# A change to a kernel

A Trainium2 kernel in Tile for eight cores. Each change is traced through the code before it is run; then its result is given, and at the end why.

## The inputs

From the reference program:

~~~python
kernel_name = 'mk_conv_preact_d2_conv_nchw32_5022cd'
~~~

The reference program's inputs, by name, type and shape, before any split over the cores:

~~~text
x: bfloat16 [16, 32, 256, 256]
L0_conv_weight: bfloat16 [32, 32, 64, 64]
L0_conv_bias: bfloat16 [32, 1, 1]
L1_conv_weight: bfloat16 [32, 32, 3, 3]
L1_conv_gamma: bfloat16 [32]
L1_conv_beta: bfloat16 [32]
L1_conv_running_mean: bfloat16 [32]
L1_conv_running_var: bfloat16 [32]
~~~

## The kernel

This version passes the check below.

~~~python
import numpy as np
import concourse.bass as bass
from concourse import mybir
from concourse.libnrt import (
    PhysicalAddress,
    get_dma_mask_from_physical,
    logical_to_physical_core_id,
)
F16 = mybir.dt.float16
BF = mybir.dt.bfloat16
F32 = mybir.dt.float32
ACT = mybir.ActivationFunctionType
ALU = mybir.AluOpType
AX = mybir.AxisListType
G8 = [list(range(8))]
RING = 10
def input_shard_spec():
    return {}
def _tables():
    n = 256
    ang = 2.0 * np.pi / n
    def cos(k):
        k = np.asarray(k) % n
        q = np.round(np.cos(ang * k) * 2.0**40) / 2.0**40
        return q
    def sin(k):
        return cos(np.asarray(k) - 64)
    f = 96 + np.arange(64)
    h = np.arange(128)
    a = np.zeros((128, 2, 128))
    for t in range(2):
        a[:, t, :64] = cos(np.outer(h + 128 * t, f))
        a[:, t, 64:] = sin(np.outer(h + 128 * t, f))
    a[:, :, 96] = 1.0
    b = np.zeros((128, 2, 2, 128))
    for t in range(2):
        c, s = cos(np.outer(h + 128 * t, f)), sin(np.outer(h + 128 * t, f))
        b[:, 0, t, :64], b[:, 0, t, 64:] = c, s
        b[:, 1, t, :64], b[:, 1, t, 64:] = -s, c
    b /= 16.0
    p = np.arange(64)
    fu = 96 + 8 * ((p % 32) // 4) + 4 * (p // 32) + p % 4
    row = (np.arange(256) - 9) % 256
    d = np.stack([cos(np.outer(fu, row)), sin(np.outer(fu, row))], axis=1) / 16.0
    w = np.arange(256)
    c, s = cos(np.outer(f, w)), sin(np.outer(f, w))
    e = np.concatenate([c + s, c - s], axis=0) / 16.0
    return (x.astype(np.float16) for x in (a, b, d, e))
def kernel(tc, ins, outs):
    nc = tc.nc
    x, wt_in = ins["x"], ins["L0_conv_weight"]
    out = outs[0]
    ta, tb, td, te = _tables()
    ch = np.arange(128) % 32
    gmask = (ch[:, None] // 2 == np.arange(16)[None, :]).astype(np.float32)
    pairm = 0.5 * (np.arange(32)[:, None] // 2 == ch[None, :] // 2).astype(np.float32)
    ta_d = nc.inline_tensor(ta, name="tab_a")
    tb_d = nc.inline_tensor(tb, name="tab_b")
    td_d = nc.inline_tensor(td, name="tab_d")
    te_d = nc.inline_tensor(te, name="tab_e")
    id_d = nc.inline_tensor(np.eye(128, dtype=np.float32), name="tab_id")
    gm_d = nc.inline_tensor(gmask, name="tab_gm")
    rep_d = nc.inline_tensor((np.arange(32)[:, None] == ch[None, :]).astype(np.float16), name="tab_rep")
    pm_d = nc.inline_tensor(pairm, name="tab_pm")
    with (
        tc.sbuf_pool(name="const", bufs=1) as cp,
        tc.sbuf_pool(name="work", bufs=1) as wp,
        tc.psum_pool(name="ps", bufs=1) as pp,
    ):
        A = cp.tile([128, 2, 128], F16, name="A")
        B = cp.tile([128, 2, 2, 128], F16, name="B")
        D = cp.tile([64, 2, 256], F16, name="D")
        E = cp.tile([128, 256], F16, name="E")
        idf = cp.tile([128, 128], F32, name="idf")
        idb = cp.tile([128, 128], BF, name="idb")
        gm = cp.tile([128, 16], F32, name="gm")
        pm = cp.tile([32, 128], F32, name="pm")
        ones = cp.tile([128, 128], F32, name="ones")
        rep = cp.tile([32, 128], F16, name="rep")
        tiny = cp.tile([128, 1], F32, name="tiny")
        nc.scalar.dma_start(out=A[:], in_=ta_d[:])
        nc.scalar.dma_start(out=idf[:], in_=id_d[:])
        nc.vector.memset(ones[:], 1.0)
        nc.scalar.activation(tiny[:], ones[:, 0:1], ACT.Sqrt)
        land = [[cp.tile([128, 4, 8 * 256], BF, name=f"land{d}{h}") for h in range(2)] for d in range(2)]
        W = cp.tile([128, 32, 256], BF, name="W")
        XM = cp.tile([128, 2, 8, 2, 128], F16, name="XM")
        SA = cp.tile([128, RING, 258], BF, name="SA")
        SB = cp.tile([128, RING, 258], BF, name="SB")
        for eo in range(2):
            nc.gpsimd.memset(XM[64 * eo : 64 * eo + 32, 1], 0.0)
            nc.gpsimd.memset(XM[64 * eo + 32 : 64 * eo + 64, 0], 0.0)
        for S in (SA, SB):
            nc.gpsimd.memset(S[:, :, 0:1], 0.0)
            nc.gpsimd.memset(S[:, :, 257:258], 0.0)
        gate = [None]
        def set_gate():
            gate[0] = nc.cur_bb.bb.instructions[-1].name
        def hold(inst):
            tc.add_manual_dep(
                inst.ins, gate[0],
                mybir.DependencyInfo(mybir.DependencyClass.Sync, mybir.DependencyReason.DATA),
                reason="loads behind the exchange",
            )
        xh_tiles = {}
        pid_s = nc.sync.partition_id()
        xb = [x[bass.ds(pid_s + 8 * b, 1)] for b in range(2)]
        prm = cp.tile([32, 5 + 288], BF, name="prm")
        def load_xh(b, k, held=False):
            t = wp.tile([128, 8, 256], BF, name="xh", tag="x4", bufs=9)
            ld = nc.sync.dma_start(
                out=t[:],
                in_=xb[b][:, 4 * k : 4 * k + 4].rearrange("o c (t p) w -> p (o c t) w", p=128),
            )
            if held:
                hold(ld)
            xh_tiles[b, k] = t
        raw = land[1][1][:].rearrange("p a (o m) -> p (a o) m", m=256)
        def load_w():
            def src(r, n):
                return wt_in[:, :, bass.ds(r, n), :].rearrange("i o u v -> i o (u v)")
            nc.sync.dma_start(out=raw[96:128], in_=src(57 - pid_s * 8, 4))
            nc.sync.dma_start(out=raw[64:96, :, 0:192], in_=src(61 - pid_s * 8, 3))
            nc.sync.dma_start(out=raw[64:96, :, 192:256], in_=src((64 - pid_s * 8) % 64, 1))
            for par in range(2):
                nc.sync.dma_start(out=W[32 * par : 32 * par + 32], in_=src(pid_s * 8 + 4 * par, 4))
        def flip_w():
            rv = raw[64:128].rearrange("p o (u v) -> p o u v", v=64)
            wv = W[64:128].rearrange("p o (u v) -> p o u v", v=64)
            nc.vector.tensor_copy(wv[:, :, :, 0], rv[:, :, ::-1, 0])
            for uu in range(4):
                nc.vector.tensor_copy(wv[:, :, uu, 1:64], rv[:, :, 3 - uu, 63:0:-1])
        def load_rows(t, b, g0, n):
            xr = xb[b].rearrange("o c (g r) w -> r (o c) g w", r=4)
            for q in range(1, 4):
                nc.sync.dma_start(out=t[32 * q : 32 * q + 32], in_=xr[q - 1][:, g0 : g0 + n])
            if g0 == 0:
                nc.sync.dma_start(out=t[0:32, 1:n], in_=xr[3][:, 0 : n - 1])
                nc.sync.dma_start(out=t[0:32, 0:1], in_=xr[3][:, 63:64])
            else:
                nc.sync.dma_start(out=t[0:32], in_=xr[3][:, g0 - 1 : g0 + n - 1])
        xa = {}
        def load_xw(b, us):
            t = wp.tile([128, 2, 256], BF, name="xw", tag="xw", bufs=2)
            load_rows(t, b, 62 if us < 0 else 0, 2)
            xa[b, us] = t
        def load_xa(b, c):
            t = wp.tile([128, 8, 256], BF, name="xa", tag="x4", bufs=9)
            load_rows(t, b, 8 * c, 8)
            xa[b, c] = t
        names = ["L0_conv_bias", "L1_conv_gamma", "L1_conv_beta", "L1_conv_running_mean", "L1_conv_running_var"]
        def load_params():
            nc.scalar.dma_start(out=gm[:], in_=gm_d[:])
            nc.scalar.dma_start(out=B[:], in_=tb_d[:])
            with nc.allow_non_contiguous_dma(reason="small parameter loads"):
                for j, nm in enumerate(names):
                    ap = ins[nm][:]
                    ap = ap.rearrange("c a b -> c (a b)") if len(ap.shape) == 3 else ap.unsqueeze(1)
                    nc.gpsimd.dma_start(out=prm[:, j : j + 1], in_=ap)
                nc.gpsimd.dma_start(
                    out=prm[:, 5:].rearrange("i (o k) -> i o k", k=9),
                    in_=ins["L1_conv_weight"].rearrange("o i a b -> i o (a b)"),
                )
            nc.gpsimd.dma_start(out=pm[:], in_=pm_d[:])
            nc.gpsimd.dma_start(out=rep[:], in_=rep_d[:])
            nc.gpsimd.dma_start(out=D[:], in_=td_d[:])
            nc.gpsimd.dma_start(out=E[:], in_=te_d[:])
        vf = cp.tile([128, 5], F32, name="vf")
        sh = cp.tile([128, 6], F32, name="sh")
        bias, gam, bet, mu, var_ = (vf[:, j : j + 1] for j in range(5))
        t0, inv, svec, nS, bs, bd = (sh[:, j : j + 1] for j in range(6))
        sg = cp.tile([128, 9, 32], F32, name="sg")
        ws = cp.tile([128, 9, 32], F16, name="ws")
        LW = cp.tile([128, 6, 3, 32], F16, name="LW")
        def prep_params():
            v = nc.vector
            nc.gpsimd.memset(LW[:], 0.0)
            v.tensor_copy(idb[:], idf[:])
            pps = pp.tile([128, 293], F32, name="pps", tag="g", bufs=1)
            nc.tensor.matmul(pps[:], rep[:], prm[:], start=True, stop=True)
            v.tensor_copy(vf[:], pps[:, 0:5])
            v.tensor_scalar(
                sg[:], pps[:, 5:].rearrange("p (o k) -> p k o", k=9), 0.0, 2.0, ALU.is_ge, ALU.mult
            )
            v.tensor_scalar(t0, var_, 1e-5, None, ALU.add)
            nc.scalar.activation(t0, t0, ACT.Sqrt)
            v.reciprocal(t0, t0)
            v.tensor_tensor(inv, t0, gam, ALU.mult)
            v.tensor_tensor(t0, mu, inv, ALU.mult)
            v.tensor_tensor(svec, bet, t0, ALU.subtract)
            v.tensor_scalar(nS, svec, -1.0, 0.0, ALU.mult, ALU.add)
            v.tensor_tensor(bs, bias, svec, ALU.add)
            dg = cp.tile([32, 32], F32, name="dg")
            v.tensor_scalar(dg[:], idf[0:32, 0:32], sh[0:32, 1:2], None, ALU.mult)
            ips = pp.tile([128, 33], F32, name="ips", tag="g", bufs=1)
            nc.tensor.matmul(ips[:, 0:32], ones[0:32, :], dg[:], start=True, stop=True)
            nc.tensor.matmul(ips[:, 32:33], pm[:], vf[0:32, 0:1], start=True, stop=True)
            v.tensor_tensor(bd, bias, ips[:, 32:33], ALU.subtract)
            v.scalar_tensor_tensor(
                ws[:], sg[:], -1.0, ips[:, 0:32].unsqueeze(1).to_broadcast([128, 9, 32]), ALU.add, ALU.mult
            )
        def prep_weights():
            taps = [
                {3: 0, 0: 1, 1: 2},
                {0: 0, 1: 1, 2: 2},
                {1: 0, 2: 1, 3: 2},
                {2: 0, 3: 1, 0: 2},
                {1: 1, 2: 2},
                {3: 0, 0: 1},
            ]
            for v, m in enumerate(taps):
                for q, kh in m.items():
                    nc.vector.tensor_copy(
                        LW[32 * q : 32 * q + 32, v], ws[32 * q : 32 * q + 32, 3 * kh : 3 * kh + 3]
                    )
        Tt, Pt, sts = {}, {}, {}
        SQ = {0: ["ad", "pd", "ad", "pd", "ad", "pd", "pd", "pp"], 1: ["pp"] * 8}
        def stage1(b, k):
            if k == 0:
                Tt[b] = wp.tile([128, 2, 128, 32], F16, name="T", tag="T", bufs=1)
                Pt[b] = wp.tile([128, 2, 16], F32, name="P", tag="P", bufs=2)
            T, P = Tt[b], Pt[b]
            xt = xh_tiles[b, k]
            tp, gr = [], {}
            for e, sq in enumerate(SQ[b][k]):
                g = 2 * k + e
                if sq == "d":
                    junk = wp.tile([128, 1024], BF, name="junk", tag="x1s", bufs=3)
                    xs = xt[:, 4 * e : 4 * e + 4, :].rearrange("p a w -> p (a w)")
                    nc.vector.scalar_tensor_tensor(
                        junk[:], xs, 1.0, xs, ALU.mult, ALU.mult, accum_out=P[:, 1, g : g + 1]
                    )
            for e, sq in enumerate(SQ[b][k]):
                g = 2 * k + e
                tps = pp.tile([128, 2, 2, 128], F32, name="tps", tag="a", bufs=3)
                blks = [
                    (im, w, t, xt[:, 2 * (2 * e + im) + t, 128 * w : 128 * w + 128])
                    for im in range(2) for w in range(2) for t in range(2)
                ]
                for im, w, t, blk in blks:
                    nc.tensor.matmul(tps[:, im, w, :], blk, A[:, t, :], start=t == 0, stop=t == 1)
                if sq == "p":
                    gram = pp.tile([128, 128], F32, name="gram", tag="g", bufs=1)
                    for n, (_, _, _, blk) in enumerate(blks):
                        nc.tensor.matmul(gram[:], blk, blk, start=n == 0, stop=n == 7)
                nc.scalar.activation(
                    T[:, :, :, 2 * g : 2 * g + 2].rearrange("p w u i -> p i w u"),
                    tps[:], ACT.Copy, scale=1.0 / 16.0,
                )
                if sq == "a":
                    junk = wp.tile([128, 1024], BF, name="junk", tag="x1s", bufs=3)
                    xs = xt[:, 4 * e : 4 * e + 4, :].rearrange("p a w -> p (a w)")
                    nc.scalar.activation(junk[:], xs, ACT.Square, accum_out=P[:, 1, g : g + 1])
                if sq == "p":
                    junk = wp.tile([128, 128], F32, name="junk", tag="junk", bufs=1)
                    nc.vector.scalar_tensor_tensor(
                        junk[:], gram[:], 1.0, idf[:], ALU.mult, ALU.mult, accum_out=P[:, 1, g : g + 1]
                    )
                nc.vector.tensor_reduce(P[:, 0, g : g + 1], tps[:, :, :, 96], AX.XY, ALU.add)
        def stats(b):
            P = Pt[b]
            junk = wp.tile([128, 128], F32, name="junk", tag="junk", bufs=1)
            jf = junk[:, 0:16]
            sps = pp.tile([128, 2, 16], F32, name="sps", tag="g", bufs=1)
            nc.tensor.matmul(
                sps[:].rearrange("p a g -> p (a g)"), ones[:], P[:].rearrange("p a g -> p (a g)"),
                start=True, stop=True,
            )
            st = wp.tile([128, 6], F32, name="st", tag="st", bufs=2)
            for s in range(2):
                nc.vector.scalar_tensor_tensor(
                    jf, sps[:, s, :], 1.0 / 131072.0, gm[:], ALU.mult, ALU.mult, accum_out=st[:, s : s + 1]
                )
            nc.vector.tensor_tensor(st[:, 2:3], st[:, 0:1], st[:, 0:1], ALU.mult)
            nc.vector.tensor_tensor(st[:, 3:4], st[:, 1:2], st[:, 2:3], ALU.subtract)
            nc.vector.tensor_scalar(st[:, 3:4], st[:, 3:4], 0.0, 1e-5, ALU.max, ALU.add)
            nc.scalar.activation(st[:, 4:5], st[:, 3:4], ACT.Sqrt)
            nc.vector.reciprocal(st[:, 4:5], st[:, 4:5])
            sts[b] = st
        def sign_bias(b):
            st = sts[b]
            nc.vector.tensor_tensor(st[:, 5:6], bd, st[:, 0:1], ALU.subtract)
        def stage2(b):
            T = Tt[b]
            Fq = wp.tile([128, 8, 2, 2, 64], F16, name="Fq", tag="FM", bufs=1)
            def part(t):
                fps = pp.tile([128, 2, 2, 128], F32, name="fps", tag="a", bufs=3)
                for s2 in range(2):
                    for j in range(2):
                        us = [8 * (2 * t + s2) + 2 * cg + j for cg in range(4)]
                        terms = [(0, 0), (0, 1), (1, 0), (1, 1)]
                        for n, (cs, w) in enumerate(terms):
                            for cg in range(4):
                                u = us[cg]
                                last = 1 if u == 32 else 3
                                if n > last:
                                    continue
                                nc.tensor.matmul(
                                    fps[32 * cg : 32 * cg + 32, s2, j, :],
                                    T[:, w, 64 * cs + u, :], B[:, cs, w, :],
                                    start=n == 0, stop=n == last,
                                    tile_position=(0, 32 * cg),
                                )
                return fps
            def evac(t, fps):
                rstd = sts[b][:, 4:5]
                for s2 in range(2):
                    o = Fq[:, 2 * t + s2].rearrange("p e j v -> p j e v")
                    i = fps[:, s2].rearrange("p j (e v) -> p j e v", v=64)
                    if s2:
                        nc.scalar.activation(o, i, ACT.Identity, scale=rstd)
                    else:
                        nc.vector.tensor_scalar(o, i, rstd, None, ALU.mult)
            stats(b)
            fps0 = part(0)
            fps1 = part(1)
            evac(0, fps0)
            fps2 = part(2)
            evac(1, fps1)
            fps3 = part(3)
            evac(2, fps2)
            evac(3, fps3)
            return Fq
        def a2a_in(cc, sem, Fq):
            n = 0
            for par in range(2):
                for eo in range(2):
                    p0 = 64 * eo + 32 * par
                    n += cc.remote_dma_broadcast_einops(
                        XM[p0 : p0 + 32, par],
                        Fq[64 * par : 64 * par + 64, :, eo].rearrange("p s j v -> p s (j v)"),
                        remote_sem=sem, rearrange="R (c i) S m -> S i R c m", sizes={"c": 2},
                    )
            return n
        mps = {}
        def mix_banks(b):
            for k in range(4):
                mps[k] = pp.tile([128, 16, 32], F32, name="mps", tag="xc"[k // 2], bufs=2)
                nc.vector.memset(mps[k][:], 0.0)
        def mix(b):
            M = wp.tile([128, 4, 16, 32], F16, name="M", tag="FM", bufs=1)
            XMv = XM[:].rearrange("p a r c m -> p (a r) c m")
            for k in range(4):
                for v4 in range(16):
                    for vq in range(4):
                        v = 16 * vq + v4
                        nc.tensor.matmul(
                            mps[k][32 * vq : 32 * vq + 16, v4, :],
                            XMv[:, :, k // 2, 64 * (k % 2) + v], W[:, :, 64 * k + v],
                            start=True, stop=True, tile_position=(0, 32 * vq),
                        )
                if k % 2:
                    nc.scalar.activation(M[:, k], mps[k][:], ACT.Copy)
                else:
                    nc.vector.tensor_copy(M[:, k], mps[k][:])
            return M
        def a2a_out(cc, sem, M, Tin):
            n = 0
            for vq in range(4):
                n += cc.remote_dma_broadcast_einops(
                    Tin[:, vq, :],
                    M[32 * vq : 32 * vq + 16].rearrange("p k v o -> p k (v o)"),
                    remote_sem=sem, rearrange="R (p S) k m -> S (p R k) m", sizes={"p": 2, "k": 4},
                )
            return n
        Tvs, Gs = {}, {}
        def untangle(b, Tin):
            Tv = wp.tile([64, 32, 64], F16, name="Tv", tag="FM", bufs=1)
            for vq in range(4):
                o = Tv[:, :, 16 * vq : 16 * vq + 16].rearrange("p o v -> p v o")
                i = Tin[:, vq].rearrange("p (v o) -> p v o", o=32)
                if vq % 2:
                    nc.scalar.activation(o, i, ACT.Copy)
                else:
                    nc.vector.tensor_copy(o, i)
            Tvs[b] = Tv
            Gs[b] = wp.tile([128, 256, 32], F16, name="G", tag="T" if b else "G", bufs=1)
        def inverse1(b, half):
            Tv, G = Tvs[b], Gs[b]
            hs = slice(128 * half, 128 * half + 128)
            for o4 in range(8):
                gps = pp.tile([128, 4, 128], F32, name="gps", tag="a", bufs=3)
                for oi in range(4):
                    for cs in range(2):
                        nc.tensor.matmul(
                            gps[64 * cs : 64 * cs + 64, oi, :], Tv[:, 4 * o4 + oi, :], D[:, cs, hs],
                            start=True, stop=True, tile_position=(0, 64 * cs),
                        )
                dst = G[:, hs, 4 * o4 : 4 * o4 + 4].rearrange("p h c -> p c h")
                if o4 % 2:
                    nc.scalar.activation(dst, gps[:], ACT.Copy)
                else:
                    nc.vector.tensor_copy(dst, gps[:])
        x1s_t = {}
        def sign_unit(b, us):
            st, G = sts[b], Gs[b]
            pos = 2 * (us + 1) % RING
            ur = us % 32
            if us < 0:
                xt = xa[b, -1][:]
            elif us == 32:
                xt = xa[b, 32][:]
            else:
                xt = xa[b, us // 4][:, 2 * (us % 4) : 2 * (us % 4) + 2, :]
            xps = pp.tile([128, 2, 256], F32, name="xps", tag="x", bufs=2)
            nc.tensor.matmul(xps[:], idb[:], xt, start=True, stop=False, skip_group_check=True)
            for s in range(2):
                g = (2 * ur + s + 2) % 64
                nc.tensor.matmul(
                    xps[:, s, :], G[:, 4 * g : 4 * g + 4, :].rearrange("p h c -> p (h c)"), E[:],
                    start=False, stop=True, skip_group_check=True,
                )
            nc.scalar.activation(SA[:, pos : pos + 2, 1:257], xps[:], ACT.Sign, bias=st[:, 5:6])
            if 0 <= us < 32:
                x1s = wp.tile([128, 2, 256], F32, name="x1s", tag="x1s", bufs=3)
                nc.scalar.activation(x1s[:], xps[:], ACT.Identity, bias=bs)
                x1s_t[b, us] = x1s
            nc.vector.tensor_copy(SB[64:128, pos : pos + 2, 1:257], SA[64:128, pos : pos + 2, 1:257])
            if pos == 0:
                nc.vector.tensor_copy(SB[0:64, RING - 1, 1:257], SA[0:64, 0, 1:257])
                nc.vector.tensor_copy(SB[0:64, 0, 1:257], SA[0:64, 1, 1:257])
            else:
                nc.vector.tensor_copy(SB[0:64, pos - 1 : pos + 1, 1:257], SA[0:64, pos : pos + 2, 1:257])
        def conv_unit(b, u, ost, so):
            pos = 2 * (u + 1) % RING
            prv = (pos - 1) % RING
            cps = pp.tile([128, 2, 256], F32, name="cps", tag="c", bufs=2)
            def mm(qo, var, kw, rhs, dst, start, stop):
                nc.tensor.matmul(
                    dst, LW[:, var, kw, :], rhs, start=start, stop=stop, tile_position=(0, 32 * qo),
                )
            jobs = []
            for qo in range(4):
                o = cps[32 * qo : 32 * qo + 32]
                if qo in (1, 2):
                    parts = [(qo, SA, pos, 2, o)]
                    if qo == 1 and u == 0:
                        parts = [(4, SA, pos, 1, o[:, 0:1]), (1, SA, pos + 1, 1, o[:, 1:2])]
                elif qo == 3:
                    parts = [(3, SB, pos, 2, o)]
                else:
                    if u == 0:
                        parts = [(5, SB, prv, 1, o[:, 0:1]), (0, SB, pos, 1, o[:, 1:2])]
                    elif pos == 0:
                        parts = [(0, SB, prv, 1, o[:, 0:1]), (0, SB, pos, 1, o[:, 1:2])]
                    else:
                        parts = [(0, SB, prv, 2, o)]
                seq = []
                for var, S, p0, n, dst in parts:
                    for kw in range(3):
                        seq.append((qo, var, kw, S[:, p0 : p0 + n, kw : kw + 256], dst, kw == 0, kw == 2))
                jobs.append(seq)
            for i in range(max(map(len, jobs))):
                for seq in jobs:
                    if i < len(seq):
                        mm(*seq[i])
            nc.vector.scalar_tensor_tensor(
                ost[:, so : so + 2, :], cps[:], nS, x1s_t.pop((b, u))[:], ALU.max, ALU.add
            )
        def store(src, r0, n, b, g0, q):
            orow = out[8 * b + r0 : 8 * b + r0 + n].rearrange("b c (g r) w -> r (b c) g w", r=4)
            src = src.rearrange("p (g w) -> p g w", w=256)
            g1 = g0 + src.shape[1]
            if q:
                nc.sync.dma_start(out=orow[q - 1][:, g0:g1], in_=src)
            elif g0 == 0:
                nc.sync.dma_start(out=orow[3][:, 0 : g1 - 1], in_=src[:, 1:])
                nc.sync.dma_start(out=orow[3][:, 63:64], in_=src[:, 0:1])
            else:
                nc.sync.dma_start(out=orow[3][:, g0 - 1 : g1 - 1], in_=src)
        ARRIVE = [(1, 2, 3), (4, 5, 6, 7)]
        def arms():
            for arm in tc.SwitchCoreId([mybir.EngineType.Pool], n=128):
                rank = arm.logical % 8
                base = arm.logical - rank
                ids = [logical_to_physical_core_id(base + r, arm.node_id_4) for r in range(8)]
                phys = [PhysicalAddress.from_phys(i, node_id=arm.node_id_4) for i in ids]
                if rank:
                    masks = {rank: get_dma_mask_from_physical(ids[rank], ids[0])}
                else:
                    masks = [get_dma_mask_from_physical(i, ids[0]) for i in ids]
                yield rank, phys, masks
        def ship(cc, k, b, g0, n, ost):
            flat = ost[:, 0:n].rearrange("p g w -> p (g w)")
            wide = slice(0, 256 * n)
            arrived, credit = cc.sems[4 * (k % 2) :][:2], cc.sems[4 * (k % 2) + 2 :][:2]
            def own():
                for q in range(4):
                    store(flat[32 * q : 32 * q + 32], 0, 1, b, g0, q)
            if k == 0:
                with tc.If(pid_s < 1):
                    own()
            for rank, phys, masks in arms():
                for h, grp in enumerate(ARRIVE):
                    L = land[k % 2][h]
                    if rank == 0:
                        if k >= 2:
                            for r in grp:
                                cc.remote_sem_update(
                                    credit[h], pid=phys[r].pnc, routing_id=phys[r].rid,
                                    dma_engine_mask=1 << (masks[r].bit_length() - 1), release=[L[:]],
                                )
                        else:
                            cc.wait_entry_barrier(synchronizes=[L[:]])
                        cc.wait_inc(
                            arrived[h], 4 * sum(bin(masks[r]).count("1") for r in grp), acquire=[L[:]]
                        )
                    elif rank in grp:
                        if k >= 2:
                            cc.wait_inc(credit[h], 1, block_collective=True)
                        p0 = 32 * (rank % 4)
                        for q in range(4):
                            cc.remote_dma(
                                L[p0 : p0 + 32, q, wide], flat[32 * q : 32 * q + 32],
                                remote_sem=arrived[h], pid=phys[0].pnc, routing_id=phys[0].rid,
                                dma_engine_mask=masks[rank],
                            )
            for h, grp in enumerate(ARRIVE):
                L = land[k % 2][h]
                with tc.If(pid_s < 1):
                    p0 = 32 * (grp[0] % 4)
                    for q in range(4):
                        store(L[p0 : p0 + 32 * len(grp), q, wide], grp[0], len(grp), b, g0, q)
                    if h and k:
                        own()
        def send_in(cc, sem, b):
            n = a2a_in(cc, sem, stage2(b))
            set_gate()
            cc.wait_inc(sem, n, acquire=[XM[:]])
        def send_out(cc, sem, b):
            n = a2a_out(cc, sem, mix(b), Tins[b])
            set_gate()
            cc.wait_inc(sem, n, acquire=[Tins[b][:]])
        Tins = [wp.tile([64, 4, 512], F16, name="Tin", tag="Tin", bufs=2) for _ in range(2)]
        later = {}
        def at(b, u, *fns):
            later.setdefault((b, u), []).extend(fns)
        for u, k in {5: 4, 7: 5, 9: 6, 11: 7}.items():
            at(0, u, lambda k=k: stage1(1, k))
        at(0, 1, lambda: inverse1(0, 1), lambda: load_xa(0, 5))
        at(0, 7, lambda: load_xa(0, 6))
        at(0, 11, lambda: load_xa(0, 7), lambda: load_xw(0, 32))
        at(0, 15, lambda: send_in(cc, cc.sems[8], 1), lambda: sign_bias(1), lambda: load_xw(1, -1), lambda: load_xa(1, 0))
        at(0, 19, lambda: mix_banks(1), lambda: send_out(cc, cc.sems[9], 1), lambda: load_xa(1, 1))
        at(0, 23, lambda: untangle(1, Tins[1]), lambda: inverse1(1, 0), lambda: load_xa(1, 2))
        at(0, 27, lambda: inverse1(1, 1), lambda: load_xa(1, 3))
        at(0, 31, lambda: load_xa(1, 4))
        for c in range(5, 8):
            at(1, 4 * c - 17, lambda c=c: load_xa(1, c))
        at(1, 11, lambda: load_xw(1, 32))
        chunks = {0: [2, 2] + [4] * 7, 1: [4] * 8}
        with tc.manual_schedule():
            load_params()
            for k in range(8):
                load_xh(0, k)
            load_w()
            load_xh(1, 0)
            mix_banks(0)
            for k in range(8):
                stage1(0, k)
            with tc.collective(replica_groups=G8, shared_outs=[XM[:]], sems=1) as cc:
                send_in(cc, cc.sems[0], 0)
            for k in range(1, 7):
                load_xh(1, k, k == 1)
            flip_w()
            stage1(1, 0)
            prep_params()
            sign_bias(0)
            prep_weights()
            with tc.collective(replica_groups=G8, shared_outs=[Tins[0][:]], sems=1) as cc:
                send_out(cc, cc.sems[0], 0)
            shared = [XM[:], Tins[1][:]] + [L[:] for pair in land for L in pair]
            load_xh(1, 7, True)
            load_xw(0, -1)
            for c in range(5):
                load_xa(0, c)
            for k in range(1, 4):
                stage1(1, k)
            untangle(0, Tins[0])
            inverse1(0, 0)
            done = 0
            with tc.collective(replica_groups=G8, shared_outs=shared, sems=10) as cc:
                for b in range(2):
                    for us in range(-1, 2):
                        sign_unit(b, us)
                    u = 0
                    for nu in chunks[b]:
                        ost = wp.tile([128, 8, 256], BF, name="ost", tag="ost", bufs=3)
                        for j in range(nu):
                            if u + 2 <= 32:
                                sign_unit(b, u + 2)
                            conv_unit(b, u, ost, 2 * j)
                            if j == nu - 1:
                                ship(cc, done, b, 2 * (u - j), 2 * nu, ost)
                                done += 1
                            for fn in later.get((b, u), ()):
                                fn()
                            u += 1
~~~

## The check

Each version is built for the chip and then run in the instruction-level simulator with its race detector on. The run must end, and the outputs must be finite and agree with the reference within bounds. A version can fail by a data race, a semaphore race, a deadlock, NaN or inf, wrong values, a read of memory that it has not written, or a refusal by the build. The simulator fills memory that was never written with NaN and refuses most reads of bytes that still belong to an earlier tile. Tile gives a tile its slot at its first write; tiles of one tag take their slots in the order in which the code first writes them, while other ready work may be reordered; a deadlock over slots is found when the kernel is built.

## Change 1, to the kernel above

~~~diff
--- before.py
+++ after.py
@@ -14,6 +14,7 @@
 AX = mybir.AxisListType
 G8 = [list(range(8))]
 RING = 10
+CREDIT = 2
 def input_shard_spec():
     return {}
 def _tables():
@@ -82,7 +83,11 @@
         nc.scalar.dma_start(out=idf[:], in_=id_d[:])
         nc.vector.memset(ones[:], 1.0)
         nc.scalar.activation(tiny[:], ones[:, 0:1], ACT.Sqrt)
-        land = [[cp.tile([128, 4, 8 * 256], BF, name=f"land{d}{h}") for h in range(2)] for d in range(2)]
+        pair = cp.tile([128, 2, 4, 1024], BF, name="pair")
+        land = [
+            [cp.tile([128, 4, 1024], BF, name=f"land{d}{h}")[:] if h == 0 or d < 2 else pair[:, d - 2] for h in range(2)]
+            for d in range(4)
+        ]
         W = cp.tile([128, 32, 256], BF, name="W")
         XM = cp.tile([128, 2, 8, 2, 128], F16, name="XM")
         SA = cp.tile([128, RING, 258], BF, name="SA")
@@ -115,7 +120,7 @@
             if held:
                 hold(ld)
             xh_tiles[b, k] = t
-        raw = land[1][1][:].rearrange("p a (o m) -> p (a o) m", m=256)
+        raw = pair[:].rearrange("p d a (o m) -> p (d a o) m", m=256)
         def load_w():
             def src(r, n):
                 return wt_in[:, :, bass.ds(r, n), :].rearrange("i o u v -> i o (u v)")
@@ -483,7 +488,8 @@
         def ship(cc, k, b, g0, n, ost):
             flat = ost[:, 0:n].rearrange("p g w -> p (g w)")
             wide = slice(0, 256 * n)
-            arrived, credit = cc.sems[4 * (k % 2) :][:2], cc.sems[4 * (k % 2) + 2 :][:2]
+            d = k % 4
+            arrived, credit = cc.sems[3 * d : 3 * d + 2], cc.sems[3 * d + 2]
             def own():
                 for q in range(4):
                     store(flat[32 * q : 32 * q + 32], 0, 1, b, g0, q)
@@ -491,23 +497,19 @@
                 with tc.If(pid_s < 1):
                     own()
             for rank, phys, masks in arms():
+                if rank == 0:
+                    if k >= 4:
+                        cc.remote_sem_update_broadcast(credit, release=land[d])
+                        cc.wait_inc(credit, CREDIT, acquire_for_writing=[tiny[:]])
+                    else:
+                        cc.wait_entry_barrier(synchronizes=land[d])
+                elif k >= 4:
+                    cc.wait_inc(credit, CREDIT, block_collective=True)
                 for h, grp in enumerate(ARRIVE):
-                    L = land[k % 2][h]
+                    L = land[d][h]
                     if rank == 0:
-                        if k >= 2:
-                            for r in grp:
-                                cc.remote_sem_update(
-                                    credit[h], pid=phys[r].pnc, routing_id=phys[r].rid,
-                                    dma_engine_mask=1 << (masks[r].bit_length() - 1), release=[L[:]],
-                                )
-                        else:
-                            cc.wait_entry_barrier(synchronizes=[L[:]])
-                        cc.wait_inc(
-                            arrived[h], 4 * sum(bin(masks[r]).count("1") for r in grp), acquire=[L[:]]
-                        )
+                        cc.wait_inc(arrived[h], 4 * sum(bin(masks[r]).count("1") for r in grp), acquire=[L])
                     elif rank in grp:
-                        if k >= 2:
-                            cc.wait_inc(credit[h], 1, block_collective=True)
                         p0 = 32 * (rank % 4)
                         for q in range(4):
                             cc.remote_dma(
@@ -516,7 +518,7 @@
                                 dma_engine_mask=masks[rank],
                             )
             for h, grp in enumerate(ARRIVE):
-                L = land[k % 2][h]
+                L = land[d][h]
                 with tc.If(pid_s < 1):
                     p0 = 32 * (grp[0] % 4)
                     for q in range(4):
@@ -540,15 +542,15 @@
         at(0, 1, lambda: inverse1(0, 1), lambda: load_xa(0, 5))
         at(0, 7, lambda: load_xa(0, 6))
         at(0, 11, lambda: load_xa(0, 7), lambda: load_xw(0, 32))
-        at(0, 15, lambda: send_in(cc, cc.sems[8], 1), lambda: sign_bias(1), lambda: load_xw(1, -1), lambda: load_xa(1, 0))
-        at(0, 19, lambda: mix_banks(1), lambda: send_out(cc, cc.sems[9], 1), lambda: load_xa(1, 1))
+        at(0, 15, lambda: send_in(cc, cc.sems[12], 1), lambda: sign_bias(1), lambda: load_xw(1, -1), lambda: load_xa(1, 0))
+        at(0, 19, lambda: mix_banks(1), lambda: send_out(cc, cc.sems[13], 1), lambda: load_xa(1, 1))
         at(0, 23, lambda: untangle(1, Tins[1]), lambda: inverse1(1, 0), lambda: load_xa(1, 2))
         at(0, 27, lambda: inverse1(1, 1), lambda: load_xa(1, 3))
         at(0, 31, lambda: load_xa(1, 4))
         for c in range(5, 8):
             at(1, 4 * c - 17, lambda c=c: load_xa(1, c))
         at(1, 11, lambda: load_xw(1, 32))
-        chunks = {0: [2, 2] + [4] * 7, 1: [4] * 8}
+        chunks = {0: [2] * 16, 1: [2] * 16}
         with tc.manual_schedule():
             load_params()
             for k in range(8):
@@ -569,7 +571,7 @@
             prep_weights()
             with tc.collective(replica_groups=G8, shared_outs=[Tins[0][:]], sems=1) as cc:
                 send_out(cc, cc.sems[0], 0)
-            shared = [XM[:], Tins[1][:]] + [L[:] for pair in land for L in pair]
+            shared = [XM[:], Tins[1][:]] + [L for both in land for L in both]
             load_xh(1, 7, True)
             load_xw(0, -1)
             for c in range(5):
@@ -579,13 +581,13 @@
             untangle(0, Tins[0])
             inverse1(0, 0)
             done = 0
-            with tc.collective(replica_groups=G8, shared_outs=shared, sems=10) as cc:
+            with tc.collective(replica_groups=G8, shared_outs=shared, sems=14) as cc:
                 for b in range(2):
                     for us in range(-1, 2):
                         sign_unit(b, us)
                     u = 0
                     for nu in chunks[b]:
-                        ost = wp.tile([128, 8, 256], BF, name="ost", tag="ost", bufs=3)
+                        ost = wp.tile([128, 4, 256], BF, name="ost", tag="ost", bufs=6)
                         for j in range(nu):
                             if u + 2 <= 32:
                                 sign_unit(b, u + 2)
~~~

### Trace

1. Hunks in order.
- `CREDIT = 2` is a new constant.
- Landing buffers: four tiles `[128, 4, 2048]` become six `[128, 4, 1024]` tiles plus `pair [128, 2, 4, 1024]`. `land[2][1]` and `land[3][1]` are its halves.
- `raw` moves from `land[1][1]` to `pair`.
- `ship`: ring depth goes from 2 to 4, with semaphores 3d, 3d+1 (arrived) and 3d+2 (credit).
- Rank 0 sends one broadcast credit and waits for it on itself. The other ranks wait for `CREDIT` once per chunk. The entry barrier now covers k = 0 to 3.
- `send_in` and `send_out` take `sems[12]` and `sems[13]`.
- Chunks become 16 of 2 units per batch.
- `shared` is rebuilt, `sems=14`, and `ost` becomes `[128, 4, 256]` with 6 slots.

2. Space. Old landing: 4 × 4 × 2048 × 2 B = 65536 B per partition. New: 6 × 8192 + 16384 = 65536 B. `ost`: 3 × 4096 = 12288 B against 6 × 2048 = 12288 B. Growth is zero. The names are `land00`, `land01`, `land10`, `land11`, `land20`, `land30`, `pair`, so no two share a one-slot tag.

3. The `raw` view. `"p d a (o m) -> p (d a o) m"` with m = 256 gives 2·4·4 = 32 rows of 256, contiguous in a partition: the same `[128, 32, 256]` as before. `raw[64:96, :, 0:192]`, `raw[64:96, :, 192:256]` and `raw[96:128]` fill what `flip_w` reads. The loads in `load_w` precede `flip_w`, and `raw` is bound before both. The comprehension now says `for both in land`, so `pair` is not confused.

4. Can remote data land in `pair` while `flip_w` still reads it? Chunk k = 2 is the first to write `pair[:, 0]`, and k = 3 writes `pair[:, 1]`. Both are in `shared`, passed as `shared_outs` to a collective opened after `flip_w`. For k < 4 rank 0 calls `cc.wait_entry_barrier(synchronizes=land[d])`, with land[0..3] each named once, before its arrived waits. The opening after `flip_w`, with all eight regions in `shared_outs`, is likely what closes their first use.

5. Shapes in `ship`. Every nu is 2, so n = 4 and `wide = slice(0, 1024)`, exactly the row of `land[d][h]`. `L[p0 : p0 + 32, q, wide]` is `[32, 1024]`, and `flat[32*q : 32*q+32]` is `[32, 4·256]`. `conv_unit` writes `ost[:, so : so + 2]` with so = 0 or 2, inside 4. In `store`, g0 = 0 gives the first three rows at 0:3 from `src[:, 1:]` plus row 63. For u = 31, g0 = 60 writes 59:63 for q = 0 and 60:64 otherwise. Coverage is full, with no repeats.

6. Hooks. `later` is keyed by (b, u), not by chunk, and every u from 0 to 31 is visited. At (0, 15) chunk k = 7 ships, then `send_in` runs; before the change the chunk ending at u = 15 also shipped first. The order is the same on all ranks.

7. Semaphore indices. d = 0 uses 0, 1, 2; d = 3 uses 9, 10, 11; the two exchanges use 12 and 13. Total 14, equal to `sems=14`. No overlap.

8. Arrived counts. The wait is `4 * sum(popcount(masks[r]))` over the group. Four `remote_dma` calls per rank each use that mask, which is the passing arithmetic. The group has its own semaphore per d.

9. Credits, k = 4, d = 0. Rank 0 issues `remote_sem_update_broadcast(credit, release=land[d])`, and the release covers both halves, so the k = 0 stores of both groups must have been read out. Each rank 1 to 7 runs `cc.wait_inc(credit, CREDIT, block_collective=True)` before its `remote_dma`. Rank 0 takes its own copy with a wait naming `tiny`, which has no later reader and is last written by the first `Sqrt`. Moving the wait out of the group loop drops none: each nonzero rank is in exactly one group.

10. Can the k = 8 credit reach rank r before its k = 4 wait has been met? The k = 8 broadcast releases both halves of `land[0]`, so it follows the k = 4 stores. Those follow rank 0's arrived waits, which need the data of all seven ranks, and each sends only after its credit wait. On rank 0, the self-wait precedes the arrived waits of k = 4, hence the stores and the next broadcast. The chain closes for every rank, through the last trip k = 31 (d = 3, after k = 27).

11. Could rank 0's self-wait hang the ring? At k it needs only the k−4 stores, issued four chunks earlier on the sync queue. Nothing from the other ranks at k is needed before the broadcast. No cycle.

12. How much does one broadcast add? The old point-to-point credit used a single-engine mask and waited for 1. The broadcast body is not printed, and the Trainium skill does not give its increment. A core has 16 DMA engines, as the Trainium skill's DMA page states; an even split over eight destinations would be 2 each, which fits `CREDIT = 2` and a copy to rank 0 itself. That split is an inference. A smaller increment would hang at k = 4; a larger one would leave a remainder and a semaphore race.

13. `ost` reuse. Six slots, one per chunk, read by `remote_dma` or by `own()`. Tile orders the seventh first write after those readers. `own()` at k = 0 precedes the arms, and later ones follow the second group's stores, as before.

14. Weighing. Buffers, shapes, indices and both sides of the credit handshake close on printed lines. The riskiest new access is the remote write into `land[k % 4]` from k = 4 on, closed by `release=land[d]` paired with `wait_inc(credit, CREDIT, block_collective=True)`. The remaining risk is the unseen increment of the broadcast, with a hang as the likeliest failure. The forecast is that the version passes.

Verdict before the run: it passes the check (chance of passing: 68 in 100).

### Result

The version passed the check.

## Why change 1 passed

A near version deadlocked:

~~~text
concourse.bass_interp.DeadlockException: Deadlock detected!
 Core 2 deadlocked waiting for Sem105 (collective_4_88), sem=2 is_ge 4 in instruction I-52551
 Core 2 deadlocked waiting for Sem136 (DMAHOSTGEN1_88), sem=112 is_ge 192 in instruction I-56315
~~~

From that version to this one:

~~~diff
--- before.py
+++ after.py
@@ -15,5 +15,5 @@
 G8 = [list(range(8))]
 RING = 10
-CREDIT = 4
+CREDIT = 2
 def input_shard_spec():
     return {}
@@ -501,4 +501,5 @@
                     if k >= 4:
                         cc.remote_sem_update_broadcast(credit, release=land[d])
+                        cc.wait_inc(credit, CREDIT, acquire_for_writing=[tiny[:]])
                     else:
                         cc.wait_entry_barrier(synchronizes=land[d])
~~~

The riskiest place is the credit that lets a rank overwrite a landing buffer. From k = 4 on, each of ranks 1 to 7 runs `cc.wait_inc(credit, CREDIT, block_collective=True)`, a real Pool wait that holds its later sends. Rank 0 grants it with `cc.remote_sem_update_broadcast(credit, release=land[d])`, after the k−4 stores have read both halves. So `CREDIT` must equal what one broadcast adds at a receiver.

The near version had `CREDIT = 4`. Its message, `sem=2 is_ge 4` on core 2, shows a count of 2 and no more. On a rank other than 0 only the credit wait asks for 4, since the arrival and exchange counts are larger, so this is a credit slot at its first use. The count cannot grow: the slot's next broadcast releases the same `land[d]`, whose stores need core 2's data, which its wait holds back. The second line, `sem=112 is_ge 192`, is likely work stuck behind that wait.

`CREDIT = 2` matches the 2 that arrived. The rule comes from the message: one such broadcast gives each receiver 2. It agrees with the settled rule that a push adds 2 per sender. On ranks 1 to 7 increments of one slot do not run together, because the k = 8 broadcast needs the k = 4 data of all seven ranks, sent only after their waits. No run shows a smaller `CREDIT`. The repair also adds rank 0's own `cc.wait_inc`, which announces the copy that rank 0 receives; core 2's missing count does not turn on that line, and no run shows either edit alone.

On a chip. No chip run of this version is shown, and a pass in the simulator leaves that open.

The trace in hindsight. Steps 9 and 10 decided it, together with the number in step 12. That number was a guess: the broadcast's body is not printed, and "an even split over eight destinations would be 2 each" was marked as inference. The pass and `sem=2` settle it as 2, and with it step 12's doubt about a smaller or larger increment.

Step 10 is false in "On rank 0, the self-wait precedes the arrived waits of k = 4, hence the stores". By default `cc.wait_inc` executes nothing; here it holds only later writes of `tiny`, of which the printed code has none, and the announced count is waited for at the end of the kernel. Step 11 is false in the same way: it treats the self-wait as something that could hold the ring at chunk k, and it holds nothing there. The order rests on `release=land[d]` and the `arrived` counts, so the conclusion stands.

The recounted sizes hold: 65536 B and 12288 B, unchanged.

To carry over. When point-to-point credits are replaced by a broadcast, check that the waited count equals what one broadcast adds at each receiver, and that the slot's next broadcast depends on data sent only after that wait.
